# A change to a kernel

A Trainium2 kernel in raw Bass. Each change is traced through the code before it is run; then its result is given, and at the end why.

## The inputs

The reference program's inputs, by name, type and shape:

~~~text
x: float32 [4, 256, 128]
ctx_512: float32 [4, 1601, 64]
L0_xattn_Wk: float32 [128, 128]
L0_xattn_bk: float32 [128]
L0_xattn_Wq: float32 [128, 128]
L0_xattn_bq: float32 [128]
L0_xattn_Wv: float32 [128, 128]
L0_xattn_bv: float32 [128]
L0_xattn_Wck: float32 [64, 128]
L0_xattn_bck: float32 [128]
L0_xattn_Wcq: float32 [128, 128]
L0_xattn_bcq: float32 [128]
L0_xattn_Wcv: float32 [64, 128]
L0_xattn_bcv: float32 [128]
L0_xattn_Wp: float32 [128, 128]
L0_xattn_bp: float32 [128]
L0_ffn_router_w: float32 [8, 128]
L0_ffn_w_gate: float32 [8, 256, 128]
L0_ffn_w_up: float32 [8, 256, 128]
L0_ffn_w_down: float32 [8, 128, 256]
L1_xattn_Wq: float32 [128, 128]
L1_xattn_bq: float32 [128]
L1_xattn_Wk: float32 [64, 128]
L1_xattn_bk: float32 [128]
L1_xattn_Wv: float32 [64, 128]
L1_xattn_bv: float32 [128]
L1_ffn_w_gate: float32 [128, 8]
L1_ffn_w_noise: float32 [128, 8]
L1_ffn_Wd: float32 [8, 128, 64]
L1_ffn_bd: float32 [8, 64]
L1_ffn_Wu: float32 [8, 64, 128]
L1_ffn_bu: float32 [8, 128]
L2_xattn_ln1_g: float32 [128]
L2_xattn_ln1_b: float32 [128]
L2_xattn_ln2_g: float32 [128]
L2_xattn_ln2_b: float32 [128]
L2_xattn_a1_wq: float32 [16, 128, 32]
L2_xattn_a1_wk: float32 [16, 128, 32]
L2_xattn_a1_wv: float32 [16, 128, 32]
L2_xattn_a1_li1_w: float32 [512, 128]
L2_xattn_a1_li1_b: float32 [128]
L2_xattn_a1_lnx_g: float32 [128]
L2_xattn_a1_lnx_b: float32 [128]
L2_xattn_a1_lny_g: float32 [128]
L2_xattn_a1_lny_b: float32 [128]
L2_xattn_a1_ln3_g: float32 [128]
L2_xattn_a1_ln3_b: float32 [128]
L2_xattn_a1_li2_w: float32 [128, 512]
L2_xattn_a1_li2_b: float32 [512]
L2_xattn_a1_li3_w: float32 [512, 128]
L2_xattn_a1_li3_b: float32 [128]
L2_xattn_a2_wq: float32 [16, 128, 32]
L2_xattn_a2_wk: float32 [16, 64, 32]
L2_xattn_a2_wv: float32 [16, 64, 32]
L2_xattn_a2_li1_w: float32 [512, 128]
L2_xattn_a2_li1_b: float32 [128]
L2_xattn_a2_lnx_g: float32 [128]
L2_xattn_a2_lnx_b: float32 [128]
L2_xattn_a2_lny_g: float32 [64]
L2_xattn_a2_lny_b: float32 [64]
L2_xattn_a2_ln3_g: float32 [128]
L2_xattn_a2_ln3_b: float32 [128]
L2_xattn_a2_li2_w: float32 [128, 512]
L2_xattn_a2_li2_b: float32 [512]
L2_xattn_a2_li3_w: float32 [512, 128]
L2_xattn_a2_li3_b: float32 [128]
L2_ffn_W1: float32 [8, 128, 512]
L2_ffn_b1: float32 [8, 512]
L2_ffn_W2: float32 [8, 512, 128]
L2_ffn_b2: float32 [8, 128]
L2_ffn_Wr: float32 [128, 8]
L2_ffn_br: float32 [8]
L2_ffn_gamma: float32 [128]
L2_ffn_beta: float32 [128]
L3_xattn_Wq: float32 [128, 1024]
L3_xattn_Wk: float32 [64, 1024]
L3_xattn_Wv: float32 [64, 1024]
L3_xattn_Wo: float32 [1024, 128]
L3_xattn_bo: float32 [128]
L3_ffn_gate_w: float32 [8, 128]
L3_ffn_w1: float32 [8, 128, 512]
L3_ffn_w2: float32 [8, 512, 128]
~~~

## The kernel

This version passes the check below. Parts that the changes do not touch are left out, as marked.

~~~python
from contextlib import ExitStack, contextmanager
import concourse.bass as bass
from concourse import mybir
F32 = mybir.dt.float32
F32R = mybir.dt.float32r
ALU = mybir.AluOpType
ACT = mybir.ActivationFunctionType
AX = mybir.AxisListType
P = 128
B, T, C = 4, 256, 128
TC, CC = 1601, 64
KA = CC + 1
TCE = TC + 1
KV = 3 * CC
NT = B * T // P
QT = T // P
H = 16
E = 8
CT = -(-TC // P)
# ... lines 20 to 23 left out
def stage(nc, name, *signals):
    with ExitStack() as es:
        sems = [es.enter_context(nc.semaphore(f"{name}_{s}")) for s in signals]
        with nc.Block() as block:
            yield (block, *sems)
        for s in sems:
            nc.sync.sem_clear(s)
        nc.all_engine_barrier(sem_only=True)
class Link:
    def __init__(self, eng, sem, base=0):
        self.eng, self.sem, self.base, self.n = eng, sem, base, 0
# ... lines 35 to 38 left out
class Space:
# ... lines 40 to 45 left out
    def __call__(self, name, shape, dt=F32):
        return self.es.enter_context(self.nc.sbuf_tensor(f"{self.name}_{name}", shape, dt))
# ... lines 48 to 51 left out
def layernorm(nc, name, src, dst, gain=None, shift=None, width=C, groups=1, last=P):
    with Space(nc, name) as sb:
# ... lines 54 to 63 left out
        with stage(nc, name, "moments", "std", "step", "affine_in") as (block, moments, std_done, step, affine_in):
            @block.sync
            def _(sp):
                if gain is not None:
                    sp.dma_start(gb[:, 0, :], rows(gain)).then_inc(affine_in, 16)
                    sp.dma_start(gb[:, 1, :], rows(shift)).then_inc(affine_in, 16)
            @block.vector
            def _(dve):
# ... lines 72 to 79 left out
                for s, r in parts:
                    nc.vector.tensor_scalar(rstd4[0:r, :, s], mv4[0:r, :, s, 1], EPS, None, ALU.add).then_inc(moments, 1)
# ... lines 82 to 85 left out
                for n in range(tiles):
                    r = P if n % K < K - 1 else last
                    nc.vector.tensor_scalar(dst[0:r, n, :], src[0:r, n, :], mv[0:r, n, 0:1],
                                            rstd[0:r, n:n + 1], ALU.subtract, ALU.mult).then_inc(step, 1)
                dve.wait_ge(step, 3 * tiles + len(parts))
                if gain is not None:
                    dve.wait_ge(affine_in, 32)
                    n = 3 * tiles + len(parts)
                    for k, op in ((0, ALU.mult), (1, ALU.add)):
                        for s, r in parts:
                            o = full(dst)[0:r, :, s]
                            row = gb[0:r, k, :].rearrange("p (g k c) -> p g k c", g=1, k=1)
                            nc.vector.tensor_tensor(o, o, row.to_broadcast(list(o.shape)), op).then_inc(step, 1)
                        n += len(parts)
                        dve.wait_ge(step, n)
            @block.scalar
            def _(act):
                act.wait_ge(moments, len(parts))
                for s, r in parts:
                    nc.scalar.activation(std4[0:r, :, s], rstd4[0:r, :, s], ACT.Sqrt).then_inc(std_done, 1)
def transpose_tokens(nc, name, g, src, outs, width=C):
# ... lines 107 to 113 stand in the diff
                for k, (_, gain, shift) in enumerate(outs):
# ... lines 115 to 145 stand in the diff
        self.hi_one = nc.dram_tensor(name + "_hi_one", [B, KA, TCE], F32).ap()
        self.tok = nc.dram_tensor(name + "_tok", [B, P, CT, KV], F32).ap()
def load_context(nc, name, raw, src):
    with stage(nc, name, "cleared", "in_") as (block, cleared, in_):
        @block.gpsimd
        def _(pool):
            nc.gpsimd.memset(raw[:, :, CT - 1, :], 0.0).then_inc(cleared, 1)
        @block.sync
        def _(sp):
            for b in range(B):
                sp.dma_start(raw[:, b, 0:CT - 1, :], src[b, 0:(CT - 1) * P, :].rearrange("(t p) c -> p t c", p=P)).then_inc(in_, 16)
            sp.wait_ge(cleared, 1)
            for b in range(B):
                sp.dma_start(raw[0:LAST, b, CT - 1, :], src[b, (CT - 1) * P:TC, :]).then_inc(in_, 16)
                sp.dma_start(raw[LAST:LAST + 1, b, CT - 1, :], src[b, TC - 1:TC, :]).then_inc(in_, 16)
            sp.wait_ge(in_, 48 * B)
def split_context(nc, name, g, ctx, raw):
    G = 4
    NU = -(-CT // G)
    with Space(nc, name) as sb:
# ... lines 166 to 168 left out
        with stage(nc, name, "turned", "hi_done", "lo_done", "tok_hi", "tok_lo", "one_set", "stored0", "stored1") as (
                block, turned, hi_done, lo_done, tok_hi, tok_lo, one_set, stored0, stored1):
# ... lines 171 to 174 left out
            def slot_free(eng, b):
                if b >= 2:
                    eng.wait_ge(stored[b % 2], 48 * (b // 2))
            @block.sync
            def _(sp):
                sp.wait_ge(one_set, 6)
                for b in range(B):
                    sp.wait_ge(hi_done, 2 * NU * (b + 1))
                    sp.wait_ge(lo_done, NU * (b + 1))
                    sp.dma_start(ctx.hi_lo[b, :, :], hi_lo[b % 2][:].bitcast(F32)).then_inc(stored[b % 2], 16)
                    sp.dma_start(ctx.hi_one[b, :, :], hi_one[b % 2][:].bitcast(F32)).then_inc(stored[b % 2], 16)
                    sp.wait_ge(tok_lo, 2 * b + 2)
                    sp.dma_start(ctx.tok[b, :, :, :], tok[b % 2][:].bitcast(F32)).then_inc(stored[b % 2], 16)
                for s in range(2):
                    sp.wait_ge(stored[s], 48 * (B // 2))
            @block.tensor
            def _(pe):
                for n in range(B * NU):
                    b, c, w = unit(n)
                    if n >= 4:
                        pe.wait_ge(hi_done, 2 * (n - 3))
                        pe.wait_ge(lo_done, n - 3)
                    for k in range(0, w, P):
                        r = min(P, w - k)
                        mm = nc.tensor.transpose(g.bank[n % 4][0:CC, k:k + r], raw[0:r, b, (c + k) // P, :], g.ident[0:r, 0:r])
                    mm.then_inc(turned, 1)
            @block.scalar
            def _(act):
                for n in range(B * NU):
                    b, c, w = unit(n)
                    if n % NU == 0:
                        slot_free(act, b)
                    act.wait_ge(turned, n + 1)
                    nc.scalar.copy(hi_lo[b % 2][0:CC, c:c + w], g.bank[n % 4][0:CC, 0:w]).then_inc(hi_done, 1)
                    nc.scalar.copy(hi_one[b % 2][0:CC, c:c + w], g.bank[n % 4][0:CC, 0:w]).then_inc(hi_done, 1)
            @block.gpsimd
            def _(pool):
                for k in range(2):
                    nc.gpsimd.memset(hi_one[k][CC:KA, :].bitcast(F32), 1.0).then_inc(one_set, 1)
                    pool.wait_ge(one_set, 3 * k + 1)
                    nc.gpsimd.memset(tok[k][:, :, CC:KA].bitcast(F32), 1.0).then_inc(one_set, 1)
                    pool.wait_ge(one_set, 3 * k + 2)
                    nc.gpsimd.memset(tok[k][:, :, 2 * CC:KV].bitcast(F32), 0.0).then_inc(one_set, 1)
                    pool.wait_ge(one_set, 3 * k + 3)
                for b in range(B):
                    slot_free(pool, b)
                    nc.gpsimd.tensor_copy(tok[b % 2][:, :, 0:CC], raw[:, b, :, :]).then_inc(tok_hi, 1)
            @block.vector
            def _(dve):
                for n in range(B * NU):
                    b, c, w = unit(n)
                    dve.wait_ge(hi_done, 2 * n + 2)
                    nc.vector.tensor_tensor(hi_lo[b % 2][CC:2 * CC, c:c + w], g.bank[n % 4][0:CC, 0:w],
                                            hi_lo[b % 2][0:CC, c:c + w].bitcast(F32), ALU.subtract).then_inc(lo_done, 1)
                    if n % NU == NU - 1:
                        dve.wait_ge(tok_hi, b + 1)
                        dve.wait_ge(one_set, 6)
                        for dst, src in ((slice(KA, 2 * CC), slice(0, CC - 1)), (slice(KV - 1, KV), slice(CC - 1, CC))):
                            nc.vector.tensor_tensor(tok[b % 2][:, :, dst], raw[:, b, :, src], tok[b % 2][:, :, src].bitcast(F32),
                                                    ALU.subtract).then_inc(tok_lo, 1)
# ... lines 235 to 260 left out
def after(eng, sem, n):
    if not isinstance(n, int) or n > 0:
        eng.wait_ge(sem, n)
def cross_attention(nc, name, g, ctx, w, normT, y, heads, D, scale, add, key_bias, query_bias):
# ... lines 265 to 273 left out
    NS = 2 if heads > 4 else B
    WV = C + KA + 1
    with Space(nc, name) as sb:
# ... lines 277 to 289 left out
        negm = [sb(f"negm{s}", [P, QT]) for s in range(2)]
        PT = sb("PT", [P, CT, T])
# ... lines 292 to 296 left out
        p_m = g.bank[0][CC:KA, 0:T]
# ... lines 298 to 303 left out
        with stage(nc, name, *names) as (
# ... lines 305 to 316 left out
            GM = min(heads, 4)
            NM = heads // GM
            @block.sync
            def _(sp):
                sp.dma_start(ws[:], w[:, :, 0:WV]).then_inc(w_in, 16)
                sp.dma_start(wvs[:], w[:, :, WV:WD]).then_inc(w_in, 16)
                for b in range(B):
                    if b >= NS:
                        sp.wait_ge(z_mm, (b - NS + 1) * heads)
                    sp.dma_start(hi_lo[b % NS][:].bitcast(F32), ctx.hi_lo[b, :, :]).then_inc(ctx_in[b % NS], 16)
                    sp.dma_start(hi_one[b % NS][:].bitcast(F32), ctx.hi_one[b, :, :]).then_inc(ctx_in[b % NS], 16)
                    sp.dma_start(tok[b % NS][:].bitcast(F32), ctx.tok[b, :, :, :]).then_inc(ctx_in[b % NS], 16)
# ... lines 329 to 343 left out
            def _(pe):
# ... lines 345 to 355 left out
                def step(at):
# ... lines 357 to 388 left out
                    for j in range(NJ):
# ... lines 390 to 395 left out
                        if o and j == 3:
# ... lines 397 to 399 left out
                            for a in range(QT):
                                mm = nc.tensor.matmul(p_o[:, a, :], zT[o.u][:, a * P:(a + 1) * P],
# ... lines 402 to 413 left out
                    if f:
# ... lines 415 to 417 left out
                        for a in range(QT):
                            mm = nc.tensor.matmul(p_m[:, a * P:(a + 1) * P], negm[f.u][:, a:a + 1], g.ident[:], start=True, stop=True)
# ... lines 420 to 425 left out
            def _(act):
                def step(at):
                    q, m, o = at(2), at(0), at(-2)
                    def exps(n):
# ... lines 430 to 432 left out
                        nc.scalar.activation(group(PT, n), p_st[n % 2][0:(P if k == 2 else LAST), 0:k * T], ACT.Exp,
                                             scale=scale).then_inc(exp_done, 1)
# ... lines 435 to 448 left out
                    if q:
                        act.wait_ge(qk_mm, q.i + 1)
                        after(act, st_mm, (q.i - 1) * NG)
                        for s in range(2):
                            dst = q_hi[q.u][s * CC:(s + 1) * CC, :]
# ... lines 454 to 462 left out
            def _(dve):
                for n in range(NM):
                    dve.wait_ge(pair_mm, n + 1)
                    hs = slice(n * GM, (n + 1) * GM)
                    ins = nc.vector.tensor_copy(ms[:, hs, :], g.bank[2 + n][:, 0:GM * KA].rearrange("p (h k) -> p h k", k=KA))
                    if query_bias:
                        ins = nc.vector.tensor_copy(bms[:, hs], g.bank[2 + n][0:KA, GM * KA:GM * KA + GM])
                    ins.then_inc(pair_sb, 1)
                dve.wait_ge(pair_sb, NM)
                def step(at):
# ... lines 473 to 477 left out
                    for j in range(NJ):
# ... lines 479 to 482 left out
                        if o and j == 5:
# ... lines 484 to 486 left out
                            for a in range(QT):
                                dst = y[:, o.b * QT + a, bass.ds(o.h * D, D)]
                                if add:
                                    ins = nc.vector.scalar_tensor_tensor(out=dst, in0=p_o[:, a, 0:D], scalar=rl[o.u][:, a:a + 1],
                                                                         in1=dst, op0=ALU.mult, op1=ALU.add)
                                else:
                                    ins = nc.vector.tensor_scalar(dst, p_o[:, a, 0:D], rl[o.u][:, a:a + 1], None, ALU.mult)
                            ins.then_inc(y_done, 1)
                        if m and j == 3:
                            low(BY_DVE[0])
                        if q and key_bias and j == 5:
                            dve.wait_ge(qk_mm, q.i + 1)
                            nc.vector.tensor_scalar(kb[q.u][CC:KA, :], p_qk[CC:KA, :], bms[CC:KA, bass.ds(q.h, 1)], None,
                                                    ALU.add).then_inc(kb_done, 1)
                    if f:
# ... lines 502 to 506 left out
                        if key_bias:
                            dve.wait_ge(kb_done, f.i + 1)
                            nc.vector.tensor_tensor(top[CC:KA, :], p_m, kb[f.u][CC:KA, :], ALU.subtract).then_inc(top_done, 1)
                            dve.wait_ge(top_done, f.i + 1)
                            nc.vector.tensor_tensor(row, top[CC:KA, :], kb[f.u][CC:KA, :], ALU.add).then_inc(m_done, 1)
                        else:
                            nc.vector.tensor_copy(row, p_m).then_inc(m_done, 1)
                    if q:
                        dve.wait_ge(q_hi_done, 2 * q.i + 2)
                        o, hi = q_lo[q.u][0:CC, :], q_hi[q.u][0:CC, :].bitcast(F32)
                        if query_bias:
                            nc.vector.scalar_tensor_tensor(out=o, in0=p_qk[0:CC, :], scalar=bms[0:CC, bass.ds(q.h, 1)], in1=hi,
                                                           op0=ALU.add, op1=ALU.subtract).then_inc(q_lo_done, 1)
# ... lines 520 to 524 left out
                dve.wait_ge(y_done, B * heads)
def self_attention(nc, name, g, wqk, bqk, wv, bv, qsrcT, kvsrcT, y, D, scale, causal):
    D1 = D + 1
    DP = 32
    R = 3 * DP
    with Space(nc, name) as sb:
        wvs = sb("wv", [C, H * D])
        bvs = sb("bv", [P, H * D]) if bv is not None else None
        bs = sb("b", [R, H, 2]) if bqk is not None else None
# ... lines 534 to 536 left out
        mask_r = sb("mask_r", [P, 2, P], F32R) if causal else None
        ident_r = sb("ident_r", [P, P], F32R) if causal else None
        wst = [sb(f"wst{s}", [C, 2, R]) for s in range(2)]
        vst = [sb(f"vst{s}", [P, QT, D1]) for s in range(2)]
        qst = [sb(f"qst{s}", [R + 1, T], F32R) for s in range(2)]
        kst = [sb(f"kst{s}", [R + 1, T], F32R) for s in range(2)]
        negm = [sb(f"negm{s}", [P, QT]) for s in range(2)]
        PT = [sb(f"PT{s}", [P, QT, T]) for s in range(2)]
        PM = [sb(f"PM{s}", [P, QT, P]) for s in range(2)] if not causal else None
        PS = [sb(f"PS{s}", [P, T]) for s in range(2)] if not causal else None
# ... lines 547 to 553 stand in the diff
        names = ["w_in", "wqk_in0", "wqk_in1", "consts", "v_mm", "v_sb", "v_set", "waits_taken", "qk_mm", "hi_done", "lo_done", "s_mm",
                 "negm_done", "m_mm", "m_done", "st_mm", "exp_done", "select_done", "z_mm", "z_sb", "o_mm", "recip_done", "y_done"]
        with stage(nc, name, *names) as (
                block, w_in, wqk_in0, wqk_in1, consts, v_mm, v_sb, v_set, waits_taken, qk_mm, hi_done, lo_done, s_mm,
                negm_done, m_mm, m_done, st_mm, exp_done, select_done, z_mm, z_sb, o_mm, recip_done, y_done):
            wqk_in = [wqk_in0, wqk_in1]
            W_IN = 16 + 16 * (bv is not None) + 16 * (bqk is not None)
            @block.sync
            def _(sp):
                sp.dma_start(wvs[:], wv).then_inc(w_in, 16)
                if bv is not None:
                    sp.dma_start(bvs[:], rows(bv)).then_inc(w_in, 16)
                if bqk is not None:
                    sp.dma_start(bs[:], bqk).then_inc(w_in, 16)
                def step(at):
                    q = at(2)
                    if q:
                        after(sp, qk_mm, q.i - 1)
# ... lines 572 to 574 left out
            def _(pool):
# ... lines 576 to 579 left out
                if causal:
# ... lines 581 to 587 left out
                    pool.wait_ge(consts, 6)
                    nc.gpsimd.tensor_copy(ident_r[:], g.ident[:]).then_inc(consts, 1)
                    pool.wait_ge(consts, 7)
                pool.wait_ge(w_in, W_IN)
                pool.wait_ge(v_sb, NT)
                def step(at):
                    m = at(0)
                    if m:
                        after(pool, z_mm, m.i - 1)
                        nc.gpsimd.tensor_copy(vst[m.u][:], V[:, m.b * QT:(m.b + 1) * QT, bass.ds(m.h, 1), :]
# ... lines 598 to 607 stand in the diff
                pe.wait_ge(w_in, W_IN)
                for n in range(NT):
                    if n >= 2:
                        pe.wait_ge(v_sb, n - 1)
                    nc.tensor.matmul(g.bank[2 + n % 2][:, 0:H * D], kvsrcT[:, 0, n * P:(n + 1) * P], wvs[:],
                                     start=True, stop=True).then_inc(v_mm, 1)
                pe.wait_ge(v_sb, NT + 2)
                pe.wait_ge(consts, 7 if causal else 2)
                def step(at):
                    q, f, m, v, o = at(2), at(1), at(0), at(-1), at(-2)
                    if q:
                        pe.wait_ge(wqk_in[q.u], q.turn * 16 + 16)
                        after(pe, lo_done, 2 * q.i - 2)
                        pe.sem_inc(waits_taken, 1)
                        for k, src in ((0, qsrcT), (1, kvsrcT)):
                            mm = nc.tensor.matmul(p_qk[q.u][k], wst[q.u][:, k, :], src[:, 0, q.b * T:(q.b + 1) * T], start=True, stop=True)
# ... lines 624 to 639 stand in the diff
                        if causal:
                            nc.tensor.matmul(z[:, P:T], vst[v.u][:, 1, :], PT[v.u][:, 1, P:T], start=True, stop=False,
                                             skip_group_check=True)
                            mm = nc.tensor.matmul(z, vst[v.u][:, 0, :], PT[v.u][:, 0, :], start=False, stop=True, skip_group_check=True)
                        else:
# ... lines 645 to 650 stand in the diff
                        pe.wait_ge(m_done, m.i + 1)
                        after(pe, exp_done, m.i - 1)
                        pe.sem_inc(waits_taken, 1)
                        for t in range(QT):
                            q0 = t * P if causal else 0
                            out = p_st[m.u][:, t * T + q0:(t + 1) * T]
                            if causal:
                                nc.tensor.matmul(out[:, 0:P], ident_r[:], mask_r[:, 1, :], start=True, stop=False,
                                                 skip_group_check=True)
                            mm = nc.tensor.matmul(out, kst[m.u][:, t * P:(t + 1) * P], qst[m.u][:, q0:T],
                                                  start=not causal, stop=True, skip_group_check=True)
                        mm.then_inc(st_mm, 1)
                    if f:
                        pe.wait_ge(lo_done, 2 * f.i + 2)
                        after(pe, negm_done, f.i)
                        pe.sem_inc(waits_taken, 1)
                        for a in range(QT):
# ... lines 668 to 672 left out
                            mm = nc.tensor.matmul(out, qst[f.u][0:R, a * P:(a + 1) * P], kst[f.u][0:R, 0:w],
                                                  start=not causal, stop=True, skip_group_check=True)
                        mm.then_inc(s_mm, 1)
                    if o:
                        pe.wait_ge(z_sb, o.i + 1)
                        after(pe, y_done, o.i)
                        pe.sem_inc(waits_taken, 1)
                        for a in range(QT):
                            mm = nc.tensor.transpose(p_o[:, a, :], zT[o.u][:, a * P:(a + 1) * P], g.ident[0:D1, 0:D1])
                        mm.then_inc(o_mm, 1)
                run_heads(pe, H, step)
            @block.scalar
            def _(act):
                act.wait_ge(w_in, W_IN)
                def step(at):
# ... lines 688 to 699 left out
                    if q:
                        act.wait_ge(qk_mm, q.i + 1)
                        after(act, st_mm, q.i - 1)
                        for k, dst in ((0, qst), (1, kst)):
                            if bqk is None:
                                nc.scalar.copy(dst[q.u][0:R, :], p_qk[q.u][k]).then_inc(hi_done, 1)
                            else:
                                nc.scalar.activation(dst[q.u][0:R, :], p_qk[q.u][k], ACT.Identity,
                                                     bias=bs[:, bass.ds(q.h, 1), k]).then_inc(hi_done, 1)
                run_heads(act, H, step)
            @block.vector
            def _(dve):
                nc.vector.memset(V[:, :, :, D:D1], 1.0 if causal else 0.0)
                dve.wait_ge(w_in, W_IN)
                for n in range(NT):
                    dve.wait_ge(v_mm, n + 1)
                    o = V[:, n, :, 0:D]
                    i_ = g.bank[2 + n % 2][:, 0:H * D].rearrange("p (h d) -> p h d", d=D)
                    if bv is None:
                        nc.vector.tensor_copy(o, i_).then_inc(v_sb, 1)
                    else:
                        nc.vector.tensor_tensor(o, i_, bvs[:].rearrange("p (h d) -> p h d", d=D), ALU.add).then_inc(v_sb, 1)
                for s in range(2):
                    nc.vector.memset(kst[s][R:R + 1, :].bitcast(F32), 1.0).then_inc(v_sb, 1)
                def step(at):
# ... lines 725 to 731 stand in the diff
                            hi = dst[f.u][blk, :].bitcast(F32)
                            if bqk is None:
                                nc.vector.tensor_tensor(dst[f.u][blk, :], p_qk[f.u][k][blk, :], hi, ALU.subtract).then_inc(lo_done, 1)
                            else:
                                nc.vector.scalar_tensor_tensor(out=dst[f.u][blk, :], in0=p_qk[f.u][k][blk, :],
                                                               scalar=bs[blk, bass.ds(f.h, 1), k], in1=hi,
                                                               op0=ALU.add, op1=ALU.subtract).then_inc(lo_done, 1)
                    if o:
                        dve.wait_ge(z_mm, o.i + 1)
                        nc.vector.tensor_copy(zT[o.u][:], p_z[o.u]).then_inc(z_sb, 1)
                    if f:
                        dve.wait_ge(s_mm, f.i + 1)
                        if causal:
                            nc.vector.tensor_reduce(negm[f.u][:, 0:1], p_s[:, 0:P], AX.X, ALU.max, negate=True)
                            nc.vector.tensor_reduce(negm[f.u][:, 1:2], p_s[:, T:2 * T], AX.X, ALU.max,
                                                    negate=True).then_inc(negm_done, 1)
                        else:
                            nc.vector.tensor_reduce(negm[f.u][:], p_s[:].rearrange("p (a t) -> p a t", t=T), AX.X,
                                                    ALU.max, negate=True).then_inc(negm_done, 1)
                    if o:
# ... lines 752 to 754 left out
                        dst = y[:, o.b * QT:(o.b + 1) * QT, bass.ds(o.h * D, D)]
                        nc.vector.tensor_tensor(dst, p_o[:, :, 0:D], rl[o.u][:].rearrange("p (a d) -> p a d", d=1).to_broadcast([P, QT, D]),
                                                ALU.mult).then_inc(y_done, 1)
                run_heads(dve, H, step)
                dve.wait_ge(y_done, B * H)
def add_tokens(nc, name, dst, src):
    with stage(nc, name, "added") as (block, added):
        @block.vector
        def _(dve):
            nc.vector.tensor_tensor(dst[:], dst[:], src[:], ALU.add).then_inc(added, 1)
            dve.wait_ge(added, 1)
def linear(nc, name, g, srcT, kc, w, bias, dst):
    with Space(nc, name) as sb:
        ws = sb("w", [P, kc, C])
        bs = sb("b", [P, C])
        with stage(nc, name, "in_", "product", "used", "step") as (block, in_, product, used, step):
            @block.sync
            def _(sp):
                sp.dma_start(ws[:], w.rearrange("(k p) c -> p k c", p=P)).then_inc(in_, 16)
                sp.dma_start(bs[:], rows(bias)).then_inc(in_, 16)
            @block.tensor
            def _(pe):
                pe.wait_ge(in_, 32)
                for n in range(NT):
                    for k in range(kc):
                        mm = nc.tensor.matmul(g.bank[n // 4][:, n % 4 * P:(n % 4 + 1) * P], srcT[:, k, n * P:(n + 1) * P],
                                              ws[:, k, :], start=(k == 0), stop=(k == kc - 1))
                    if n % 4 == 3:
                        mm.then_inc(product, 1)
            @block.vector
            def _(dve):
                link = Link(dve, step)
                dve.wait_ge(in_, 32)
                link(nc.vector.tensor_tensor(dst[:], dst[:], bs[:].rearrange("p (a c) -> p a c", a=1).to_broadcast([P, NT, C]), ALU.add))
                for n in range(2):
                    dve.wait_ge(product, n + 1)
                    o = dst[:, 4 * n:4 * n + 4, :]
                    link(nc.vector.tensor_tensor(o, o, g.bank[n][:].rearrange("p (a c) -> p a c", c=C), ALU.add))
def hidden(nc, name, g, srcT, w, bias, dstT, fc):
    with Space(nc, name) as sb:
        ws = sb("w", [P, fc * P])
        bs = sb("b", [P, fc])
        with stage(nc, name, "in_", "product", "done") as (block, in_, product, done):
            @block.sync
            def _(sp):
                sp.dma_start(ws[:], w).then_inc(in_, 16)
                sp.dma_start(bs[:], bias).then_inc(in_, 16)
            @block.tensor
            def _(pe):
                pe.wait_ge(in_, 32)
                for n in range(2 * fc):
                    f, half = n // 2, n % 2
                    if n >= 4:
                        pe.wait_ge(done, n - 3)
                    nc.tensor.matmul(g.bank[n % 4][:], ws[:, f * P:(f + 1) * P], srcT[:, 0, half * 512:half * 512 + 512],
                                     start=True, stop=True).then_inc(product, 1)
            @block.scalar
            def _(act):
                for n in range(2 * fc):
                    f, half = n // 2, n % 2
                    act.wait_ge(product, n + 1)
                    nc.scalar.activation(dstT[:, f, half * 512:half * 512 + 512], g.bank[n % 4][:], ACT.Gelu,
                                         bias=bs[:, f:f + 1]).then_inc(done, 1)
def experts(nc, name, g, srcT, w1, b1, w2, wts, dst, kind, FC, FP=P):
# ... lines 819 to 823 left out
    with Space(nc, name) as sb:
# ... lines 825 to 831 left out
        with stage(nc, name, "w_in0", "w_in1", "up_mm", "up_free", "gate_done", "h_done", "down_mm", "down_free") as (
# ... lines 833 to 836 left out
            def _(sp):
                with sp.Fori(0, E // 2) as k:
                    for u in range(2):
                        sp.wait_ge(down_mm, k * 4 + 2 * u)
                        e = bass.ds(k * 2 + u, 1)
                        sp.dma_start(w1s[u][:], w1[e, :, :].rearrange("a k t -> (a k) t")).then_inc(w_in[u], 16)
                        sp.dma_start(w2s[u][:], w2[e, :, :].rearrange("a k t -> (a k) t")).then_inc(w_in[u], 16)
                        if b1 is not None:
                            sp.dma_start(b1s[u][:], b1[e, :, :].rearrange("a k t -> (a k) t")).then_inc(w_in[u], 16)
            @block.tensor
            def _(pe):
                pe.sem_inc(down_mm, 2)
                with pe.Fori(0, E // 2) as k:
                    for u in range(2):
                        e = k * 2 + u
                        pe.wait_ge(w_in[u], (k + 1) * NW)
                        for n in range(NH):
                            half, f = n // FC, n % FC
# ... lines 855 to 857 left out
                            mm = nc.tensor.matmul(p_up[s][0:FP, :], w1s[u][:, f * FP:(f + 1) * FP], x, start=True, stop=True)
                            if gated:
                                mm = nc.tensor.matmul(p_up[2 + s][0:FP, :], w1s[u][:, (FC + f) * FP:(FC + f + 1) * FP], x,
                                                      start=True, stop=True)
                            mm.then_inc(up_mm, 1)
                        for half in range(2):
                            pe.wait_ge(h_done, e * NH + (half + 1) * FC)
                            pe.wait_ge(down_free, e * 2 + half + 1)
                            for n in range(4):
                                for f in range(FC):
                                    t = (half * 4 + n) * P
                                    mm = nc.tensor.matmul(p_dn[half][:, n * P:(n + 1) * P], hT[:, f, t:t + P],
# ... lines 870 to 928 left out
            def _(sp):
                sp.dma_start(b2s[:], b2).then_inc(in_, 16)
            @block.tensor
            def _(pe):
                for n in range(NT):
                    mm = nc.tensor.transpose(g.bank[n // 4][0:E, n % 4 * P:(n % 4 + 1) * P], wts[:, n, :], g.ident[:])
                    mm.then_inc(turned, 1)
                pe.wait_ge(kept, 2)
                pe.wait_ge(in_, 16)
                for n in range(NT):
                    nc.tensor.matmul(g.bank[2 + n // 4][:, n % 4 * P:(n % 4 + 1) * P], wT[:, n * P:(n + 1) * P], b2s[:],
                                     start=True, stop=True).then_inc(product, 1)
            @block.vector
            def _(dve):
                link = Link(dve, step)
                for n in range(2):
                    dve.wait_ge(turned, 4 * n + 4)
                    nc.vector.tensor_copy(wT[:, n * 512:(n + 1) * 512], g.bank[n][0:E, :]).then_inc(kept, 1)
                for n in range(2):
                    dve.wait_ge(product, 4 * n + 4)
                    o = dst[:, 4 * n:4 * n + 4, :]
                    link(nc.vector.tensor_tensor(o, o, g.bank[2 + n][:].rearrange("p (a c) -> p a c", c=C), ALU.add))
class Picks:
    def __init__(self, nc, sb, link, n):
        self.nc, self.link, self.n = nc, link, n
# ... lines 954 to 958 left out
    def wide(self, ap):
        return ap[:].to_broadcast([P, self.n, E])
    def first(self, onehot, top, s):
        nc, link = self.nc, self.link
# ... lines 963 to 968 left out
        nc, link = self.nc, self.link
        link(nc.vector.tensor_scalar(self.r[:], onehot[:], -1.0, 1.0, ALU.mult, ALU.add))
        link(nc.vector.tensor_tensor(out[:], s[:], self.r[:], ALU.mult))
        link(nc.vector.scalar_tensor_tensor(out=out[:], in0=onehot[:], scalar=LOWEST, in1=out[:], op0=ALU.mult, op1=ALU.add))
def router(nc, name, g, kind, srcT, wr, wts, br=None):
    n = B if kind == "batch" else NT
    with Space(nc, name) as sb:
# ... lines 976 to 986 left out
        with stage(nc, name, "in_", "mean_done", "logits", "exp_in", "exp_out", "step") as (
                block, in_, mean_done, logits, exp_in, exp_out, step):
            @block.sync
            def _(sp):
                sp.dma_start(wrs[:], wr).then_inc(in_, 16)
                if br is not None:
                    sp.dma_start(brs[:].rearrange("p a e -> p (a e)"), rows(br)).then_inc(in_, 16)
            @block.tensor
            def _(pe):
                pe.wait_ge(in_, 16 if br is None else 32)
                if kind == "batch":
                    pe.wait_ge(mean_done, 1)
                for i in range(n):
                    lhsT = meanw[:, i, :] if kind == "batch" else srcT[:, 0, i * P:(i + 1) * P]
                    nc.tensor.matmul(g.bank[0][:, i * E:(i + 1) * E], lhsT, wrs[:], start=True, stop=True).then_inc(logits, 1)
            @block.scalar
            def _(act):
                for k in range({"mixer": 2, "top2": 1, "batch": 2}[kind]):
                    act.wait_ge(exp_in, k + 1)
                    i_, o = (d[:, k], ex[:, k])
                    if kind == "mixer" or (kind == "batch" and k == 0):
                        nc.scalar.activation(o, i_, ACT.Exp).then_inc(exp_out, 1)
                    else:
                        nc.scalar.activation(u2[:], u1[:], ACT.Exp).then_inc(exp_out, 1)
            @block.vector
            def _(dve):
# ... lines 1013 to 1015 left out
                wide = pick.wide
                if kind == "batch":
# ... lines 1018 to 1020 left out
                    dve.sem_inc(mean_done, 1)
                dve.wait_ge(logits, n)
                link(v.tensor_copy(s[:], g.bank[0][:, 0:n * E].rearrange("p (n e) -> p n e", e=E)))
                if kind == "mixer":
                    def near(k, sc, top):
                        link(v.tensor_tensor(d[:, k], sc[:], wide(top), ALU.subtract))
                        dve.sem_inc(exp_in, 1)
# ... lines 1028 to 1032 left out
                    def gate(k, u):
                        dve.wait_ge(exp_out, k + 1)
# ... lines 1035 to 1048 left out
                if kind == "batch":
# ... lines 1050 to 1052 left out
                    dve.sem_inc(exp_in, 1)
                    dve.wait_ge(exp_out, 1)
# ... lines 1055 to 1061 left out
                dve.sem_inc(exp_in, 1)
                dve.wait_ge(exp_out, 2 if kind == "batch" else 1)
                link(v.tensor_scalar(u1[:], u2[:], 1.0, None, ALU.add))
                link(v.reciprocal(u1[:], u1[:]))
                link(v.tensor_tensor(u2[:], u2[:], u1[:], ALU.mult))
                if kind == "top2":
                    link(v.tensor_scalar(u1[:], u1[:], 0.5, None, ALU.mult))
                    link(v.tensor_scalar(u2[:], u2[:], 0.5, None, ALU.mult))
                link(v.tensor_tensor(oh1[:], oh1[:], wide(u1), ALU.mult))
                link(v.tensor_tensor(oh2[:], oh2[:], wide(u2), ALU.mult))
                if kind == "batch":
                    for a in range(QT):
                        link(v.tensor_tensor(wts[:].rearrange("p (b a) e -> p b a e", a=QT)[:, :, a, :], oh1[:], oh2[:], ALU.add))
                else:
                    link(v.tensor_tensor(wts[:], oh1[:], oh2[:], ALU.add))
def expert_choice(nc, name, g, srcT, wr, wts, keep):
    with Space(nc, name) as sb:
        wrs = sb("wr", [C, E])
        s = sb("s", [P, NT, E])
        top = sb("top", [P, NT, 1])
        pr = sb("pr", [P, NT, E])
# ... lines 1083 to 1093 stand in the diff
            @block.gpsimd
            def _(pool):
                nc.gpsimd.memset(before[:], 1.0).then_inc(made, 1)
                pool.wait_ge(made, 1)
                nc.gpsimd.affine_select(out=before[:], in_=before[:], compare_op=ALU.is_gt, fill=0.0, base=0,
                                        pattern=[[P, QT], [-1, T]], channel_multiplier=1).then_inc(made, 1)
            @block.tensor
            def _(pe):
                pe.wait_ge(in_, 16)
                for i in range(NT):
                    nc.tensor.matmul(g.bank[0][:, i * E:(i + 1) * E], srcT[:, 0, i * P:(i + 1) * P], wrs[:],
                                     start=True, stop=True).then_inc(logits, 1)
                for b in range(B):
                    pe.wait_ge(wide_done, b + 1)
                    for e in range(E):
                        i = b * E + e
                        if i >= 4:
                            pe.wait_ge(spread, i - 3)
                        for a in range(QT):
                            mm = nc.tensor.matmul(g.bank[1 + i % 4][:, a * P:(a + 1) * P], prw[:, b % 2, e, a, :], g.ident[:],
                                                  start=True, stop=True)
                        mm.then_inc(compared, 1)
            @block.scalar
            def _(act):
                act.wait_ge(exp_in, 1)
                nc.scalar.activation(pr[:], s[:], ACT.Exp).then_inc(exp_out, 1)
                for i in range(B * E):
                    b, e = i // E, i % E
                    act.wait_ge(compared, i + 1)
                    if b >= 2 and e == 0:
                        act.wait_ge(made, 2 + b - 1)
                    nc.scalar.copy(prt[:, b % 2, e, :], g.bank[1 + i % 4][:, 0:T]).then_inc(spread, 1)
            @block.vector
            def _(dve):
                link = Link(dve, step)
                v = nc.vector
                dve.wait_ge(logits, NT)
                link(v.tensor_copy(s[:], g.bank[0][:, 0:NT * E].rearrange("p (n e) -> p n e", e=E)))
                link(v.tensor_reduce(top[:], s[:], AX.X, ALU.max))
                link(v.tensor_tensor(s[:], s[:], top[:].to_broadcast([P, NT, E]), ALU.subtract))
                dve.sem_inc(exp_in, 1)
                dve.wait_ge(exp_out, 1)
                link(v.tensor_reduce(top[:], pr[:], AX.X, ALU.add))
                link(v.reciprocal(top[:], top[:]))
                link(v.tensor_tensor(pr[:], pr[:], top[:].to_broadcast([P, NT, E]), ALU.mult))
                dve.wait_ge(made, 2)
                def widen(b):
                    for a in range(QT):
                        link(v.tensor_copy(prw[:, b % 2, :, a, :],
                                           pr[:, b * QT + a, :].rearrange("p (e a) -> p e a", a=1).to_broadcast([P, E, P])))
                    dve.sem_inc(wide_done, 1)
                widen(0)
                for b in range(B):
# ... lines 1147 to 1159 stand in the diff
                link(v.tensor_tensor(wts[:], rank[:], pr[:], ALU.mult))
class Global:
    pass
def build(nc, a, out, sublayers=8):
    with ExitStack() as es:
        def sb(name, shape):
            return es.enter_context(nc.sbuf_tensor(name, shape, F32))
        g = Global()
        g.bank = [es.enter_context(nc.psum_tensor(f"bank{i}", [P, 512], F32)) for i in range(8)]
        g.ident = sb("ident", [P, P])
# ... lines 1170 to 1174 left out
        with stage(nc, "start", "in_", "made") as (block, in_, made):
            @block.sync
            def _(sp):
                sp.dma_start(x[:], xv(a["x"])).then_inc(in_, 16)
                sp.wait_ge(in_, 16)
            @block.gpsimd
            def _(pool):
                nc.gpsimd.memset(g.ident[:], 0.0).then_inc(made, 1)
                pool.wait_ge(made, 1)
                nc.gpsimd.affine_select(out=g.ident[:], in_=g.ident[:], compare_op=ALU.not_equal, fill=1.0, base=0,
                                        pattern=[[-1, P]], channel_multiplier=1).then_inc(made, 1)
                pool.wait_ge(made, 2)
# ... lines 1187 to 1194 left out
        def cross(ctx, name, w, y, heads, D, scale, add, key_bias, bq=True):
# ... lines 1196 to 1263 left out
                    def _(dve):
                        nc.vector.tensor_copy(r[:], x1[:]).then_inc(copied, 1)
                        dve.wait_ge(copied, 1)
# ... lines 1267 to 1295 left out
            def _(sp):
                sp.dma_start(xv(out), x[:]).then_inc(stored, 16)
                sp.wait_ge(stored, 16)
def layout(v, np):
# ... lines 1300 to 1320 left out
    D = C // H
# ... lines 1322 to 1357 left out
~~~

## The check

Each version is built for the chip and then run in the instruction-level simulator with its race detector on. The run must end, and the outputs must be finite and agree with the reference within bounds. A version can fail by a data race, a semaphore race, a deadlock, NaN or inf, wrong values, a read of memory that it has not written, or a refusal by the build. The simulator fills memory that was never written with NaN and refuses most reads of bytes that still belong to an earlier tile.

## Change 1, to the kernel above

~~~diff
--- before.py
+++ after.py
@@ -107,7 +107,7 @@
     kc = width // P
     with Space(nc, name) as sb:
         cols = sb("cols", [P, 2 * len(outs)])
-        with stage(nc, name, "turned", "kept", "cols_in") as (block, turned, kept, cols_in):
+        with stage(nc, name, "turned", "kept", "kept_act", "cols_in") as (block, turned, kept, kept_act, cols_in):
             n_cols = sum(gain is not None for _, gain, _ in outs)
             @block.sync
             def _(sp):
@@ -115,31 +115,46 @@
                     if gain is not None:
                         sp.dma_start(cols[:, 2 * k:2 * k + 1], gain.rearrange("(n a) -> n a", a=1)).then_inc(cols_in, 16)
                         sp.dma_start(cols[:, 2 * k + 1:2 * k + 2], shift.rearrange("(n a) -> n a", a=1)).then_inc(cols_in, 16)
+            def done(eng, n):
+                if n > 0:
+                    eng.wait_ge((kept, kept_act)[(n - 1) % 2], (n + 1) // 2)
             @block.tensor
             def _(pe):
                 for i in range(kc * 2):
                     c, half = i // 2, i % 2
-                    if i >= 2:
-                        pe.wait_ge(kept, i - 1)
+                    done(pe, i - 3)
                     for n in range(4):
-                        mm = nc.tensor.transpose(g.bank[i % 2][:, n * P:(n + 1) * P],
+                        mm = nc.tensor.transpose(g.bank[i % 4][:, n * P:(n + 1) * P],
                                                  src[:, half * 4 + n, c * P:(c + 1) * P], g.ident[:])
                     mm.then_inc(turned, 1)
             @block.vector
             def _(dve):
                 if n_cols:
                     dve.wait_ge(cols_in, 32 * n_cols)
-                for i in range(kc * 2):
-                    c, half = i // 2, i % 2
+                for i in range(0, kc * 2, 2):
                     dve.wait_ge(turned, i + 1)
                     for k, (dst, gain, _) in enumerate(outs):
-                        o = dst[:, c, half * 512:half * 512 + 512]
+                        o = dst[:, i // 2, 0:512]
                         if gain is None:
-                            ins = nc.vector.tensor_copy(o, g.bank[i % 2][:])
+                            ins = nc.vector.tensor_copy(o, g.bank[i % 4][:])
                         else:
-                            ins = nc.vector.tensor_scalar(o, g.bank[i % 2][:], cols[:, 2 * k:2 * k + 1],
+                            ins = nc.vector.tensor_scalar(o, g.bank[i % 4][:], cols[:, 2 * k:2 * k + 1],
                                                           cols[:, 2 * k + 1:2 * k + 2], ALU.mult, ALU.add)
                     ins.then_inc(kept, 1)
+            @block.scalar
+            def _(act):
+                if n_cols:
+                    act.wait_ge(cols_in, 32 * n_cols)
+                for i in range(1, kc * 2, 2):
+                    act.wait_ge(turned, i + 1)
+                    for k, (dst, gain, _) in enumerate(outs):
+                        o = dst[:, i // 2, 512:1024]
+                        if gain is None:
+                            ins = nc.scalar.copy(o, g.bank[i % 4][:])
+                        else:
+                            ins = nc.scalar.activation(o, g.bank[i % 4][:], ACT.Identity, bias=cols[:, 2 * k + 1:2 * k + 2],
+                                                       scale=cols[:, 2 * k:2 * k + 1])
+                    ins.then_inc(kept_act, 1)
 class Context:
     def __init__(self, nc, name):
         self.hi_lo = nc.dram_tensor(name + "_hi_lo", [B, P, TCE], F32).ap()
@@ -547,7 +562,7 @@
         zT = [sb(f"zT{s}", [D1, T]) for s in range(2)]
         rl = [sb(f"rl{s}", [P, QT]) for s in range(2)]
         p_qk = [[g.bank[n][0:R, k * T:(k + 1) * T] for k in range(2)] for n in (0, 3)]
-        p_m = g.bank[1][64:65, 0:T]
+        p_m = [g.bank[6 + s][64:65, T:2 * T] for s in range(2)]
         p_o = g.bank[1][:, T:T + QT * D1].rearrange("p (a d) -> p a d", d=D1)
         p_s, p_st = g.bank[2], [g.bank[4], g.bank[5]]
         p_z = [g.bank[6 + s][0:D1, 0:T] for s in range(2)]
@@ -598,10 +613,11 @@
                                               .rearrange("p t a d -> p t (a d)")).then_inc(v_set, 1)
                         if not causal:
                             pool.wait_ge(exp_done, m.i + 1)
-                            nc.gpsimd.tensor_tensor(PS[m.u][:], PT[m.u][:, 0, :], PT[m.u][:, 1, :], ALU.add).then_inc(select_done, 1)
+                            pool.sem_inc(waits_taken, 1)
                             for t in range(QT):
                                 nc.gpsimd.affine_select(out=PM[m.u][:, t, :], in_=PT[m.u][:, t, t * P:(t + 1) * P], compare_op=ALU.is_gt,
                                                         fill=0.0, base=0, pattern=[[-1, P]], channel_multiplier=1).then_inc(select_done, 1)
+                            nc.gpsimd.tensor_tensor(PS[m.u][:], PT[m.u][:, 0, :], PT[m.u][:, 1, :], ALU.add).then_inc(select_done, 1)
                 run_heads(pool, H, step)
             @block.tensor
             def _(pe):
@@ -624,16 +640,16 @@
                         mm.then_inc(qk_mm, 1)
                     if m:
                         pe.wait_ge(negm_done, m.i + 1)
-                        after(pe, y_done, m.i - 2)
+                        after(pe, m_done, m.i - 1)
                         pe.sem_inc(waits_taken, 1)
                         for a in range(QT):
-                            mm = nc.tensor.matmul(p_m[:, a * P:(a + 1) * P], negm[m.u][:, a:a + 1], g.ident[:], start=True, stop=True)
+                            mm = nc.tensor.matmul(p_m[m.u][:, a * P:(a + 1) * P], negm[m.u][:, a:a + 1], g.ident[:], start=True, stop=True)
                         mm.then_inc(m_mm, 1)
                     if v:
                         pe.wait_ge(v_set, v.i + 1)
                         pe.wait_ge(exp_done, v.i + 1)
                         if not causal:
-                            pe.wait_ge(select_done, 3 * v.i + 3)
+                            pe.wait_ge(select_done, 3 * v.i + 2)
                         after(pe, z_sb, v.i - 1)
                         pe.sem_inc(waits_taken, 1)
                         z = p_z[v.u]
@@ -645,6 +661,8 @@
                             nc.tensor.matmul(z[:, 0:P], vst[v.u][:, 0, :], PM[v.u][:, 0, :], start=True, stop=False, skip_group_check=True)
                             nc.tensor.matmul(z[:, 0:P], vst[v.u][:, 1, :], PT[v.u][:, 1, 0:P], start=False, stop=False, skip_group_check=True)
                             nc.tensor.matmul(z[:, P:T], vst[v.u][:, 1, :], PM[v.u][:, 1, :], start=False, stop=False, skip_group_check=True)
+                            pe.wait_ge(select_done, 3 * v.i + 3)
+                            pe.sem_inc(waits_taken, 1)
                             mm = nc.tensor.matmul(z, sums[:], PS[v.u][:], start=False, stop=True, skip_group_check=True)
                         mm.then_inc(z_mm, 1)
                     if m:
@@ -725,7 +743,7 @@
                     f, m, o = at(1), at(0), at(-2)
                     if m:
                         dve.wait_ge(m_mm, m.i + 1)
-                        nc.vector.tensor_copy(qst[m.u][R:R + 1, :], p_m).then_inc(m_done, 1)
+                        nc.vector.tensor_copy(qst[m.u][R:R + 1, :], p_m[m.u]).then_inc(m_done, 1)
                     if f:
                         dve.wait_ge(hi_done, 2 * f.i + 2)
                         for k, dst, blk in ((0, qst, slice(DP, 2 * DP)), (1, kst, slice(2 * DP, R))):
@@ -1083,11 +1101,11 @@
         prw = sb("prw", [P, 2, E, QT, P])
         prt = sb("prt", [P, 2, E, T])
         before = sb("before", [P, QT, T])
-        cmp_ = sb("cmp", [P, 2, T])
+        cmp_ = sb("cmp", [P, 3, T])
         ahead = sb("ahead", [P, 2, E, T])
         rank = sb("rank", [P, NT, E])
-        with stage(nc, name, "in_", "logits", "exp_in", "exp_out", "made", "wide", "spread", "compared", "step") as (
-                block, in_, logits, exp_in, exp_out, made, wide_done, spread, compared, step):
+        with stage(nc, name, "in_", "logits", "exp_in", "exp_out", "made", "wide", "spread", "compared", "compares", "step") as (
+                block, in_, logits, exp_in, exp_out, made, wide_done, spread, compared, compares, step):
             @block.sync
             def _(sp):
                 sp.dma_start(wrs[:], wr).then_inc(in_, 16)
@@ -1147,13 +1165,19 @@
                     if b + 1 < B:
                         widen(b + 1)
                     for a in range(QT):
-                        for e in range(E):
-                            dve.wait_ge(spread, b * E + e + 1)
-                            pc = pr[:, b * QT + a, e:e + 1]
-                            link(v.scalar_tensor_tensor(out=cmp_[:, e % 2, :], in0=prt[:, b % 2, e, :], scalar=pc,
-                                                        in1=before[:, a, :], op0=ALU.is_equal, op1=ALU.mult))
-                            link(v.scalar_tensor_tensor(out=ahead[:, a, e, :], in0=prt[:, b % 2, e, :], scalar=pc,
-                                                        in1=cmp_[:, e % 2, :], op0=ALU.is_gt, op1=ALU.add))
+                        for e in range(E + 1):
+                            if e < E:
+                                dve.wait_ge(spread, b * E + e + 1)
+                                if e >= 3:
+                                    dve.wait_ge(compares, (b * QT + a) * 2 * E + 2 * e - 3)
+                                v.scalar_tensor_tensor(out=cmp_[:, e % 3, :], in0=prt[:, b % 2, e, :], scalar=pr[:, b * QT + a, e:e + 1],
+                                                       in1=before[:, a, :], op0=ALU.is_equal, op1=ALU.mult).then_inc(compares, 1)
+                            if e >= 1:
+                                k = e - 1
+                                dve.wait_ge(compares, (b * QT + a) * 2 * E + max(1, 2 * k))
+                                v.scalar_tensor_tensor(out=ahead[:, a, k, :], in0=prt[:, b % 2, k, :], scalar=pr[:, b * QT + a, k:k + 1],
+                                                       in1=cmp_[:, k % 3, :], op0=ALU.is_gt, op1=ALU.add).then_inc(compares, 1)
+                        dve.wait_ge(compares, (b * QT + a + 1) * 2 * E)
                         link(v.tensor_reduce(rank[:, b * QT + a, :], ahead[:, a], AX.X, ALU.add))
                     dve.sem_inc(made, 1)
                 link(v.tensor_scalar(rank[:], rank[:], float(keep), None, ALU.is_lt))
~~~

### Trace

1. Hunks in order.
 - transpose_tokens: semaphore `kept_act` is new, PSUM rotates over `g.bank[i % 4]`, even units go to VectorE (`kept`), odd units to ScalarE (`kept_act`), and PE waits through `done`.
 - self_attention: `p_m` moves from bank 1 to `g.bank[6 + s][64:65, T:2 * T]`, doubled.
 - Pool: the PS add moves after the two selects, with a new `sem_inc(waits_taken)`.
 - PE m block: `after(pe, y_done, m.i - 2)` becomes `after(pe, m_done, m.i - 1)`; the v block splits its `select_done` wait into 3i+2 and 3i+3.
 - DVE copies `p_m[m.u]`.
 - expert_choice: `cmp_` grows from two slots to three, and semaphore `compares` replaces the links of the compare pairs.

2. transpose_tokens, PE side. Unit i overwrites the bank of unit i-4. With n = i-3, `done` picks semaphore (i-4)%2 and count (i-2)//2. At i=4 it is `kept` ≥ 1, which is unit 0. At i=5 it is `kept_act` ≥ 1, unit 1. At i=6 it is `kept` ≥ 2, unit 2; at i=7 `kept_act` ≥ 2, unit 3. Each names the reader of the bank about to be written. For kc=1 only i=0,1 run and no wait is needed.

3. transpose_tokens, readers. DVE i=0,2,.. waits `turned` ≥ i+1; ACT i=1,3,.. the same. With several outs only the last instruction increments. Could an earlier read still be running? ScalarE and VectorE queues are strict FIFO by the Trainium skill's PSUM page, and the increment sits on the last instruction, so the last completion follows the others. DVE reads banks 0 and 2, ACT banks 1 and 3, so they never meet. Destinations are columns 0:512 and 512:1024 of the same `dst`, together the old range. Values: `Identity` with scale=gain and bias=shift is gain*x+shift, matching the mult/add pair. ACT has its own `cols_in` wait. Its operands are [P,1] SBUF pointers and PSUM input, both legal on ScalarE.

4. Stage end. Nobody waits for the final `kept_act`. Is the clear ordered? `hidden` ends the same way with ScalarE's last `done`, and the earlier `kept` for kc=1 was never waited; the block exit followed by `sem_clear` is thus what orders it, and ScalarE takes part there already.

5. p_m placement. D is 8 or 32, D1 is 9 or 33, T=256: `p_z[s]` is partitions 0..8 or 0..32, columns 0:256; `p_m[s]` is partition 64, columns 256:512. No bytes overlap, 512 fp32 fill the bank, and the quadrants are 0 (0 and 1 for D1=33) for `p_z` and 2 for `p_m`. `start=True` on p_m clears bits in quadrant 2 only, so z bits are untouched.

6. Could two engines be in one bank even so? Take step i with u = i%2.
 - PE writes p_m(i) in bank 6+u. It waits `negm_done` ≥ i+1. DVE emits that in step i-1.
 - DVE step i waits `m_mm` ≥ i+1, reads p_m(i), and only later copies z(i-2), also from bank 6+u. So the p_m(i) write precedes that z read.
 - PE's z(i-1) goes to bank 6+(1-u) while DVE reads bank 6+u.
 - PE then waits `m_done` ≥ i+1 in the second m block, before step i+1.
 - z(i) in step i+1 writes bank 6+u after `z_sb` ≥ i-1, hence after z(i-2) was read, and after p_m(i) was read.
 First trip i=0: no z exists, and `after` drops non-positive counts. Last trips only run v and o; p_m is no longer written. Even a bank-wide view finds the pairs ordered.

7. z(i-2) must survive p_m(i) in its bank: p_m writes one row of another quadrant, and the z group was already ended by its `stop=True` matmul. DVE reads intact data.

8. p_m reuse. p_m(i) overwrites p_m(i-2): `m_done` ≥ i-1 means heads 0..i-2 are copied. At i=2 it requires 1, head 0. Closed.

9. The removed `y_done` wait. What did it protect? p_m and p_o shared bank 1. Bank 1 now holds only p_o in the printed lines, and its writer keeps `after(pe, y_done, o.i)`. Other PE writes have their own waits: p_qk `lo_done`, p_s `negm_done`, p_st `exp_done`, p_z `z_sb`. Nothing printed leans on the old wait.

10. Pool and `select_done`. New counts for head i: selects 3i+1 and 3i+2, add 3i+3. PE waits 3v.i+2 before the PM matmuls, and 3v.i+3 before the PS matmul. Could the add's increment stand in for a select? The skill says GpSimd's queue is strict FIFO, each core working through instructions in order; an instruction completes when all cores are done, so completions keep order. The Pool `tok_hi` copies for b=0 and b=1 are also unseparated, with DVE waiting for the first count. No race follows.
 PT is read by Pool and PE; z_mm(i) follows the PS matmul, which follows 3i+3, so z_mm still covers all Pool reads. PM/PS reuse is held by `after(pool, z_mm, m.i - 1)`. ScalarE's waits before rewriting PT are in left-out lines; totals at 3i+3 are unchanged.

11. Deadlock through the wait inside the z group? The PS add needs `exp_done` ≥ i+1 and earlier z_mm only, and PE had already waited for that exp_done. `waits_taken` has no printed waiter, so Pool's increments cannot satisfy anything.

12. expert_choice counts, per (b,a) with base 16(2b+a). Issue order: c0=1, c1=2, a0=3, c2=4, a1=5, c3=6, a2=7, …, c7=14, a6=15, a7=16. So c_e is 2e for e≥1, and a_k is 2k+3 for k≤6.
 - a_k waits max(1,2k): k=0→1 (c0), k=1→2 (c1), k=4→8 (c4), k=7→14 (c7). Each is its own compare.
 - c_e, e≥3, overwrites slot e%3, read last by a_{e-3} at 2e-3: e=3→3 (a0), e=7→11 (a4). The wait equals it.
 Every waited count has already been issued: for e=3, a0 precedes c3. No self-deadlock. DVE is FIFO, so the counts name the instructions.

13. Group edges. `dve.wait_ge(compares, (b*QT+a+1)*16)` precedes the reduce, so `ahead[:, a]` is complete and cmp_ slots are free for the next a. The last value is 8*16=128. The DVE FIFO reduce of `ahead` for batch b lies before the next batch's write; its Link body is left out, but `dve.sem_inc(made, 1)` after it follows the same use as `exp_in`. prt reuse through `made` follows all compares. All operands start at partition 0. `cmp_` adds 1 KiB per partition.

14. Weighing: all counts agree with the operations they name. The riskiest access is p_m beside p_z in banks 6 and 7; it is closed by `dve.wait_ge(m_mm, m.i + 1)` ahead of the z copy, with `after(pe, z_sb, v.i - 1)`. Remaining doubt sits in unseen ScalarE lines and in the partial `select_done` wait. The forecast is a pass.

Verdict before the run: it passes the check (chance of passing: 86 in 100).

### Result

The version passed the check.

## Why change 1 passed

A near version failed with a data race:

~~~text
RaceCondition: Single-core race (core 0)
WRITE(l3router_cmp) without proper synchronization with prior op READ(l3router_cmp) which is DVE instruction #5291, but this WRITE is only synchronized with DVE instructions through #5290.
[cut]
~~~

From that version to this one:

~~~diff
--- before.py
+++ after.py
@@ -1102,5 +1102,5 @@
         prt = sb("prt", [P, 2, E, T])
         before = sb("before", [P, QT, T])
-        cmp_ = sb("cmp", [P, 2, T])
+        cmp_ = sb("cmp", [P, 3, T])
         ahead = sb("ahead", [P, 2, E, T])
         rank = sb("rank", [P, NT, E])
@@ -1169,13 +1169,13 @@
                             if e < E:
                                 dve.wait_ge(spread, b * E + e + 1)
-                                if e >= 2:
-                                    dve.wait_ge(compares, (b * QT + a) * 2 * E + 2 * e - 2)
-                                v.scalar_tensor_tensor(out=cmp_[:, e % 2, :], in0=prt[:, b % 2, e, :], scalar=pr[:, b * QT + a, e:e + 1],
+                                if e >= 3:
+                                    dve.wait_ge(compares, (b * QT + a) * 2 * E + 2 * e - 3)
+                                v.scalar_tensor_tensor(out=cmp_[:, e % 3, :], in0=prt[:, b % 2, e, :], scalar=pr[:, b * QT + a, e:e + 1],
                                                        in1=before[:, a, :], op0=ALU.is_equal, op1=ALU.mult).then_inc(compares, 1)
                             if e >= 1:
                                 k = e - 1
-                                dve.wait_ge(compares, (b * QT + a) * 2 * E + (2 * e - 1 if e < E else 2 * E - 1))
+                                dve.wait_ge(compares, (b * QT + a) * 2 * E + max(1, 2 * k))
                                 v.scalar_tensor_tensor(out=ahead[:, a, k, :], in0=prt[:, b % 2, k, :], scalar=pr[:, b * QT + a, k:k + 1],
-                                                       in1=cmp_[:, k % 2, :], op0=ALU.is_gt, op1=ALU.add).then_inc(compares, 1)
+                                                       in1=cmp_[:, k % 3, :], op0=ALU.is_gt, op1=ALU.add).then_inc(compares, 1)
                         dve.wait_ge(compares, (b * QT + a + 1) * 2 * E)
                         link(v.tensor_reduce(rank[:, b * QT + a, :], ahead[:, a], AX.X, ALU.add))
~~~

The place most likely to break is the reuse of the `cmp_` slots. VectorE issues, for each `(b, a)`, c0, c1, a0, c2, a1, c3, …, c7, a6, a7, where c writes a slot and a reads it. Their `compares` counts are c0=1 and c_e=2e for e≥1, a_k=2k+3 for k≤6, and a7=16.

In the near version two slots rotated. c_e overwrote the slot read by a_(e-2), whose count is 2e-1, but the wait was `2 * e - 2`, one short: at e=2 it asked for 2 while a0 is 3. That reader is the instruction just ahead of c_e. The message fits: a write of `l3router_cmp` against a read by #5291, with synchronization only through #5290. It does not print the write's id; the first overwrite that is one short is c2, so the e involved is likely 2.

With three slots c_e overwrites what a_(e-3) read, count 2e-3, and the wait is exactly `2 * e - 3` (e=3→3, e=7→11). The group-end wait at `(b * QT + a + 1) * 2 * E` frees all three slots before the next `a`.

The rule comes from the message: on VectorE a read must be covered by a wait or an explicit drain before a later VectorE instruction rewrites its bytes, issue order notwithstanding. The skill measures stale same-engine read-after-write on VectorE; it does not measure this write-after-read case.

The trace in hindsight. The forecast was right. Step 12 decided it: it gives a_k as 2k+3, so the last reader of the slot is at 2e-3, and "The wait equals it". Step 13 adds the edge between groups. Step 14 names p_m beside p_z as the riskiest access, while the near version broke at `cmp_`, which step 12 had already closed. Steps 9, 10 and 13 lean on left-out lines: other bank 1 users, ScalarE's waits before rewriting PT, and the `Link` body that orders the reduce. The pass settles these for the simulator, along with the partial `select_done` wait of step 10; a chip was not run.

To carry over. When links after every VectorE instruction are replaced by counted waits over rotating slots, number the increments in issue order and check that each overwrite waits for the count of the slot's last reader, not merely for the instruction before that reader.
